# A change to a kernel

A Trainium2 kernel in Tile for eight cores. Each change is traced through the code before it is run; then its result is given, and at the end why.

## The inputs

From the reference program:

~~~python
kernel_name = 'mk_macaron_d1_jaxref_r8_4e8ae1'
~~~

The reference program's inputs, by name, type and shape, before any split over the cores:

~~~text
L0_attn_x: bfloat16 [4, 512, 128]
L0_attn_in_proj_w: bfloat16 [512, 128]
L0_attn_conv_w: bfloat16 [256, 1, 4]
L0_attn_conv_b: bfloat16 [256]
L0_attn_x_proj_w: bfloat16 [40, 256]
L0_attn_dt_proj_w: bfloat16 [256, 8]
L0_attn_dt_proj_b: bfloat16 [256]
L0_attn_A_log: bfloat16 [256, 16]
L0_attn_D: bfloat16 [256]
L0_attn_out_proj_w: bfloat16 [128, 256]
L0_ffn_gate_w: bfloat16 [8, 128]
L0_ffn_w1: bfloat16 [8, 512, 128]
L0_ffn_w2: bfloat16 [8, 128, 512]
L0_ffn_w3: bfloat16 [8, 512, 128]
~~~

## The kernel

This version passes the check below.

~~~python
import concourse.tile as tile
from concourse import mybir
import concourse.bass as bass
F32 = mybir.dt.float32
BF = mybir.dt.bfloat16
I32 = mybir.dt.int32
U32 = mybir.dt.uint32
AF = mybir.ActivationFunctionType
OP = mybir.AluOpType
AX = mybir.AxisListType
ALL8 = [list(range(8))]
def input_shard_spec():
    return {
        "L0_attn_x": (("core_a", "core_b"), "hbm", None),
        "L0_attn_A_log": ("hbm", None),
        "L0_attn_dt_proj_w": ("hbm", None),
        "L0_attn_dt_proj_b": ("hbm",),
        "L0_attn_D": ("hbm",),
    }
def kernel(tc, ins, outs):
    nc = tc.nc
    ins = {k: v[(slice(None),) * len(v.shape)] for k, v in ins.items()}
    V, S, G, T = nc.vector, nc.scalar, nc.gpsimd, nc.tensor
    with tc.sbuf_pool(name="w", bufs=1) as wp, tc.sbuf_pool(name="a", bufs=1) as ap, \
            tc.sbuf_pool(name="d", bufs=3) as dp, tc.psum_pool(name="ps", bufs=1) as ps:
        def pbank(tag="h", bufs=5, dt=F32, shape=(128, 512)):
            return ps.tile(list(shape), dt, name="ps_" + tag, tag=tag, bufs=bufs)
        x_bf = ap.tile([128, 2, 128], BF, name="x_bf")
        nc.scalar.dma_start(out=x_bf[:], in_=ins["L0_attn_x"].rearrange("b (j p) h -> p (b j) h", p=128))
        gw = wp.tile([8, 128], BF, name="gw")
        nc.scalar.dma_start(out=gw[:], in_=ins["L0_ffn_gate_w"])
        w1T = wp.tile([128, 8, 512], BF, name="w1T")
        w3T = wp.tile([128, 8, 512], BF, name="w3T")
        w2T = wp.tile([128, 8, 4, 128], BF, name="w2T")
        for e in range(8):
            nc.sync.dma_start_transpose(out=w1T[:, e:e + 1, :], in_=ins["L0_ffn_w1"][e])
            nc.sync.dma_start_transpose(out=w3T[:, e:e + 1, :], in_=ins["L0_ffn_w3"][e])
            nc.sync.dma_start_transpose(out=w2T[:, e], in_=ins["L0_ffn_w2"][e])
        ipT = wp.tile([128, 1, 512], BF, name="ipT")
        nc.sync.dma_start_transpose(out=ipT[:], in_=ins["L0_attn_in_proj_w"])
        opT = wp.tile([128, 2, 128], BF, name="opT")
        nc.sync.dma_start_transpose(out=opT[:], in_=ins["L0_attn_out_proj_w"])
        xpT = wp.tile([128, 2, 32], BF, name="xpT")
        nc.sync.dma_start_transpose(out=xpT[:], in_=ins["L0_attn_x_proj_w"][8:40])
        xp8 = wp.tile([8, 256], BF, name="xp8")
        nc.scalar.dma_start(out=xp8[:], in_=ins["L0_attn_x_proj_w"][0:8])
        dtw = wp.tile([128, 8], BF, name="dtw")
        nc.scalar.dma_start(out=dtw[:], in_=ins["L0_attn_dt_proj_w"])
        alog = wp.tile([16, 128], BF, name="alog")
        nc.scalar.dma_start(out=alog[:], in_=ins["L0_attn_A_log"].rearrange("(i d) s -> i (d s)", d=8))
        cwb = wp.tile([128, 1024], BF, name="cwb")
        nc.scalar.dma_start(out=cwb[:], in_=ins["L0_attn_conv_w"].rearrange("d o k -> (o d k)").partition_broadcast(128))
        vec = wp.tile([128, 4], BF, name="vec")
        nc.scalar.dma_start(out=vec[:, 0:2], in_=ins["L0_attn_conv_b"].rearrange("(c p) -> p c", p=128))
        nc.scalar.dma_start(out=vec[:, 2:3], in_=ins["L0_attn_dt_proj_b"].rearrange("(p o) -> p o", o=1))
        nc.scalar.dma_start(out=vec[:, 3:4], in_=ins["L0_attn_D"].rearrange("(p o) -> p o", o=1))
        pid_v = V.partition_id()
        b2 = V.snap((pid_v // 2) * 2)
        half = V.snap(pid_v % 2)
        idb = wp.tile([128, 128], BF, name="idb")
        idf = wp.tile([128, 128], F32, name="idf")
        G.memset(idf[:], 0.0)
        G.affine_select(out=idf[:], in_=idf[:], compare_op=OP.not_equal, fill=1.0, base=0,
                        pattern=[[-1, 128]], channel_multiplier=1)
        V.tensor_copy(idb[:], idf[:])
        iota8 = wp.tile([128, 8], F32, name="iota8")
        G.iota(iota8[:], pattern=[[1, 8]], base=0, channel_multiplier=0, allow_small_or_imprecise_dtypes=True)
        R = wp.tile([128, 16, 8, 16], BF, name="R")
        G.memset(R[:], 0.0)
        G.affine_select(out=R[:], in_=R[:], compare_op=OP.not_equal, fill=1.0, base=0,
                        pattern=[[-8, 16], [-1, 8], [0, 16]], channel_multiplier=1)
        E0 = wp.tile([128, 248], BF, name="E0")
        G.memset(E0[:], 1.0)
        G.affine_select(out=E0[:], in_=E0[:], compare_op=OP.is_ge, fill=0.0, base=16 * 120,
                        pattern=[[-16, 248]], channel_multiplier=1)
        G.affine_select(out=E0[:], in_=E0[:], compare_op=OP.is_ge, fill=0.0, base=15 - 16 * 120,
                        pattern=[[16, 248]], channel_multiplier=-1)
        vecf = wp.tile([128, 4], F32, name="vecf")
        V.tensor_copy(vecf[:], vec[:])
        x_f = ap.tile([128, 2, 128], F32, name="x_f")
        V.tensor_copy(x_f[:], x_bf[:])
        gps = pbank(tag="m", bufs=1, dt=BF, shape=(128, 8))
        T.transpose(gps[:], gw[:], idb[:8, :8])
        gT = wp.tile([128, 8], F32, name="gT")
        V.tensor_copy(gT[:], gps[:])
        def layernorm(xt, out):
            st = dp.tile([128, 2, 6], F32, name="st", tag="st")
            mv = dp.tile([128, 2, 2], F32, name="mv", tag="mv")
            for j in range(2):
                V.bn_stats(st[:, j, :], xt[:, j, :])
            for j in range(2):
                V.bn_aggr(mv[:, j, :], st[:, j, :])
            v = dp.tile([128, 2, 1], F32, name="v", tag="v")
            V.tensor_scalar(v[:], mv[:, :, 1:2], 1e-5, None, OP.add)
            yb = dp.tile([128, 2, 1], I32, name="yb", tag="yb")
            V.tensor_scalar(yb[:], v[:].bitcast(I32), 1, None, OP.logical_shift_right)
            yi = dp.tile([128, 2, 1], I32, name="yi", tag="yi")
            V.tensor_scalar(yi[:], yb[:], -1.0, 1597463007.0, OP.mult, OP.add)
            y = yi[:].bitcast(F32)
            for it in range(3):
                t1 = dp.tile([128, 2, 1], F32, name="t1", tag="t1")
                V.scalar_tensor_tensor(t1[:], y, -0.5, y, OP.mult, OP.mult)
                t2 = dp.tile([128, 2, 1], F32, name="t2", tag="t2")
                V.tensor_tensor(t2[:], t1[:], v[:], OP.mult)
                yn = dp.tile([128, 2, 1], F32, name="yn", tag="yn")
                V.scalar_tensor_tensor(yn[:], t2[:], 1.5, y, OP.add, OP.mult)
                y = yn[:]
            for j in range(2):
                V.tensor_scalar(out[:, j, :], xt[:, j, :], mv[:, j, 0:1], y[:, j, :], OP.subtract, OP.mult)
        def ffn(xt, xo, nm):
            xn = ap.tile([128, 2, 128], F32, name="xn", tag="xn")
            layernorm(xt, xn)
            xnT = ap.tile([128, 256], BF, name="xnT", tag="xnT")
            xnTf = ap.tile([128, 256], F32, name="xnTf", tag="xnTf")
            pt = pbank(tag="m", bufs=1)
            for j in range(2):
                T.transpose(pt[:, j * 128:(j + 1) * 128], xn[:, j, :], idf[:])
            S.copy(xnT[:], pt[:, :256])
            V.tensor_copy(xnTf[:], pt[:, :256])
            sp = pbank(tag="m", bufs=1, shape=(128, 2, 8))
            for j in range(2):
                T.matmul(sp[:, j, :], xnTf[:, j * 128:(j + 1) * 128], gT[:], start=True, stop=True)
            s = ap.tile([128, 2, 8], F32, name="s", tag="s")
            V.tensor_copy(s[:], sp[:])
            top = ap.tile([128, 2, 8], F32, name="top", tag="top")
            idx = ap.tile([128, 2, 8], U32, name="idx", tag="idx")
            for j in range(2):
                V.max(top[:, j, :], s[:, j, :])
                V.max_index(idx[:, j, :], top[:, j, :], s[:, j, :])
            idf2 = ap.tile([128, 2, 2], F32, name="idf2", tag="idf2")
            V.tensor_copy(idf2[:], idx[:, :, 0:2])
            SH = [128, 2, 2, 8]
            def kb(t):
                return t.rearrange("p j k -> p k j").unsqueeze(3).broadcast_to(SH)
            def eb(t):
                return t.unsqueeze(1).broadcast_to(SH)
            def g4(n):
                return ap.tile(SH, F32, name=n, tag="g_" + n)
            oh, d, fac, keep, th, num, den, ee = [g4(n) for n in ("oh", "d", "fac", "keep", "th", "num", "den", "ee")]
            V.tensor_tensor(oh[:], iota8[:].unsqueeze(1).unsqueeze(1).broadcast_to(SH), kb(idf2[:]), OP.is_equal)
            V.tensor_tensor(d[:], kb(top[:, :, 0:2]), eb(s[:]), OP.subtract)
            V.tensor_scalar(d[:], d[:], 0.0, None, OP.max)
            ab = ap.tile([128, 2, 8], F32, name="ab", tag="ab")
            V.scalar_tensor_tensor(ab[:], s[:], -1.0, s[:], OP.mult, OP.max)
            V.tensor_tensor(fac[:], kb(top[:, :, 0:2]), eb(ab[:]), OP.max)
            V.scalar_tensor_tensor(keep[:].rearrange("p k j e -> p (k j e)"), fac[:].rearrange("p k j e -> p (k j e)"),
                                   0.02, d[:].rearrange("p k j e -> p (k j e)"), OP.mult, OP.is_ge)
            V.scalar_tensor_tensor(keep[:, 1], oh[:, 0], 0.0, keep[:, 1], OP.is_equal, OP.mult)
            S.activation(th[:], d[:], AF.Tanh, scale=0.5)
            V.scalar_tensor_tensor(num[:].rearrange("p k j e -> p (k j e)"), th[:].rearrange("p k j e -> p (k j e)"),
                                   1.0, keep[:].rearrange("p k j e -> p (k j e)"), OP.subtract, OP.mult)
            V.tensor_scalar(den[:], th[:], 1.0, None, OP.add)
            V.reciprocal(den[:], den[:])
            V.tensor_tensor(ee[:], num[:], den[:], OP.mult)
            ssum = ap.tile([128, 2, 2], F32, name="ssum", tag="ssum")
            V.tensor_reduce(ssum[:], ee[:], AX.X, OP.add)
            V.reciprocal(ssum[:], ssum[:])
            wk = g4("wk")
            V.tensor_tensor(wk[:], oh[:], ssum[:].unsqueeze(3).broadcast_to(SH), OP.mult)
            wt = ap.tile([128, 2, 8], F32, name="wt", tag="wt")
            V.tensor_tensor(wt[:], wk[:, 0], wk[:, 1], OP.add)
            wb = ap.tile([128, 2, 8], BF, name="wb", tag="wb")
            V.tensor_scalar(wb[:], wt[:], -0.5, None, OP.mult)
            xw = ap.tile([128, 8, 256], BF, name="xw", tag="xw")
            for q in range(4):
                wps = pbank(shape=(128, 2, 2, 128))
                for k in range(2):
                    for j in range(2):
                        e = 2 * q + k
                        T.matmul(wps[:, k, j, :], wb[:, j, e:e + 1].broadcast_to([128, 128]), idb[:], start=True, stop=True)
                V.tensor_tensor(xw[:, 2 * q:2 * q + 2, :], wps[:].rearrange("p k j t -> p k (j t)"),
                                xnT[:].unsqueeze(1).broadcast_to([128, 2, 256]), OP.mult)
            ys = [pbank(tag="y", bufs=2, shape=(128, 128)) for _ in range(2)]
            for e in range(8):
                for g in range(2):
                    h1 = pbank(shape=(128, 2, 256))
                    h3 = pbank(shape=(128, 2, 256))
                    for k in range(2):
                        c = 2 * g + k
                        T.matmul(h1[:, k, :], w1T[:, e, c * 128:(c + 1) * 128], xnT[:], start=True, stop=True)
                    for k in range(2):
                        c = 2 * g + k
                        T.matmul(h3[:, k, :], w3T[:, e, c * 128:(c + 1) * 128], xw[:, e, :], start=True, stop=True)
                    s1 = dp.tile([128, 2, 256], BF, name="s1", tag="s1")
                    S.activation(s1[:], h1[:], AF.Silu)
                    hh = dp.tile([128, 2, 256], BF, name="hh", tag="hh")
                    V.tensor_tensor(hh[:], h3[:], s1[:], OP.mult)
                    for k in range(2):
                        c = 2 * g + k
                        for j in range(2):
                            T.matmul(ys[j][:], hh[:, k, j * 128:(j + 1) * 128], w2T[:, e, c, :],
                                     start=(e == 0 and c == 0), stop=(e == 7 and c == 3))
            for j in range(2):
                V.tensor_tensor(xo[:, j, :], ys[j][:], xt[:, j, :], OP.add)
        x1 = ap.tile([128, 2, 128], F32, name="x1")
        ffn(x_f, x1, "f1")
        wc = wp.tile([128, 4, 256], BF, name="wc")
        G.tensor_tensor(wc[:], ipT[:, 0, 0:256].unsqueeze(1).broadcast_to([128, 4, 256]),
                        cwb[:].rearrange("p (d k) -> p k d", k=4), OP.mult)
        wz = wp.tile([128, 128], BF, name="wz")
        V.tensor_copy(wz[:], ipT[:, 0, bass.ds(half * 128 + 256, 128)])
        dps = pbank(tag="m", bufs=1, dt=BF, shape=(8, 128))
        T.transpose(dps[:], dtw[:], idb[:])
        dtwT = wp.tile([8, 128], BF, name="dtwT")
        V.tensor_copy(dtwT[:], dps[:])
        wdt = wp.tile([128, 2, 128], BF, name="wdt")
        wps2 = pbank(tag="m", bufs=1, shape=(128, 2, 128))
        for c in range(2):
            T.matmul(wps2[:, c, :], xp8[:, c * 128:(c + 1) * 128], dtwT[:], start=True, stop=True)
        V.tensor_copy(wdt[:], wps2[:])
        wB = wp.tile([128, 2, 8, 16], BF, name="wB")
        wC = wp.tile([128, 2, 8, 16], BF, name="wC")
        G.tensor_copy(wB[:], xpT[:, :, 0:16].unsqueeze(2).broadcast_to([128, 2, 8, 16]))
        G.tensor_copy(wC[:], xpT[:, :, 16:32].unsqueeze(2).broadcast_to([128, 2, 8, 16]))
        aps = pbank(tag="m", bufs=1, dt=BF, shape=(128, 16))
        T.transpose(aps[:], alog[:], idb[:16, :16])
        An = wp.tile([128, 16], F32, name="An")
        S.activation(An[:], aps[:], AF.Exp)
        G.tensor_scalar(An[:], An[:], -1.0, None, OP.mult)
        dD = wp.tile([128, 128], BF, name="dD")
        G.tensor_scalar(dD[:], idb[:], vecf[:, 3:4], None, OP.mult)
        xn2 = ap.tile([128, 2, 128], BF, name="xn2")
        layernorm(x1, xn2)
        mine = ap.tile([128, 256], BF, name="mine")
        pt2 = pbank(tag="m", bufs=1, dt=BF, shape=(128, 256))
        for j in range(2):
            T.transpose(pt2[:, j * 128:(j + 1) * 128], xn2[:, j, :], idb[:])
        V.tensor_copy(mine[:], pt2[:])
        every = ap.tile([128, 8, 256], BF, name="every")
        with tc.collective(replica_groups=ALL8, shared_outs=[every[:]], sems=1) as cc:
            (recv,) = cc.sems
            n = cc.remote_dma_broadcast_einops(every[:], mine[:], remote_sem=recv, repeat="R p f -> S p R f")
            cc.wait_inc(recv, n, acquire=[every[:]])
        xin = ap.tile([128, 515], BF, name="xin")
        V.memset(xin[:, 0:3], 0.0)
        V.tensor_copy(xin[:, 3:515], every[:, bass.ds(b2, 2), :])
        u = ap.tile([128, 2, 512], BF, name="u")
        for c in range(2):
            up = pbank()
            for k in range(4):
                T.matmul(up[:], wc[:, k, c * 128:(c + 1) * 128], xin[:, k:k + 512], start=(k == 0), stop=(k == 3))
            S.activation(u[:, c, :], up[:], AF.Silu, bias=vecf[:, c:c + 1])
        zp = pbank()
        T.matmul(zp[:], wz[:], xin[:, 3:515], start=True, stop=True)
        sz = ap.tile([128, 512], BF, name="sz")
        S.activation(sz[:], zp[:], AF.Silu)
        uo = ap.tile([128, 512], BF, name="uo")
        V.tensor_copy(uo[:], u[:, bass.ds(half, 1), :])
        dtp = pbank()
        for c in range(2):
            T.matmul(dtp[:], wdt[:, c, :], u[:, c, :], start=(c == 0), stop=(c == 1))
        dt_ = ap.tile([128, 512], BF, name="dt_")
        S.activation(dt_[:], dtp[:], AF.Softplus, bias=vecf[:, 2:3])
        dtu = ap.tile([128, 512], BF, name="dtu")
        V.tensor_tensor(dtu[:], dt_[:], uo[:], OP.mult)
        Br = ap.tile([128, 512], BF, name="Br")
        Cr = ap.tile([128, 512], BF, name="Cr")
        for w_, o_ in ((wB, Br), (wC, Cr)):
            bp = pbank()
            for c in range(2):
                T.matmul(bp[:], w_[:, c].rearrange("p a b -> p (a b)"), u[:, c, :], start=(c == 0), stop=(c == 1))
            V.tensor_copy(o_[:], bp[:])
        yp = pbank(tag="y", bufs=2)
        T.matmul(yp[:], dD[:], uo[:], start=True, stop=False)
        for i in range(16):
            Ri = R[:, i].rearrange("p a b -> p (a b)")
            p1 = pbank()
            T.matmul(p1[:], Ri, dt_[:], start=True, stop=True)
            p2 = pbank()
            T.matmul(p2[:], Ri, dtu[:], start=True, stop=True)
            dA = dp.tile([128, 512], F32, name="dA", tag="dA")
            S.activation(dA[:], p1[:], AF.Exp, scale=An[:, i:i + 1])
            dx = dp.tile([128, 512], BF, name="dx", tag="dx")
            S.copy(dx[:], p2[:])
            dB = dp.tile([128, 512], BF, name="dB", tag="dB")
            G.tensor_tensor(dB[:], dx[:], Br[:], OP.mult)
            hs = dp.tile([128, 512], BF, name="hs", tag="hs")
            V.tensor_tensor_scan(hs[:], dA[:], dB[:], 0.0, OP.mult, OP.add)
            hC = dp.tile([128, 512], BF, name="hC", tag="hC")
            V.tensor_tensor(hC[:], hs[:], Cr[:], OP.mult)
            T.matmul(yp[:], E0[:, 120 - 8 * i:248 - 8 * i], hC[:], start=False, stop=(i == 15))
        yg = ap.tile([128, 512], BF, name="yg")
        V.tensor_tensor(yg[:], yp[:], sz[:], OP.mult)
        yall = ap.tile([128, 8, 512], BF, name="yall")
        with tc.collective(replica_groups=ALL8, shared_outs=[yall[:]], sems=1) as cc:
            (recv,) = cc.sems
            n = cc.remote_dma_broadcast_einops(yall[:], yg[:], remote_sem=recv, repeat="R p f -> S p R f")
            cc.wait_inc(recv, n, acquire=[yall[:]])
        yo = ap.tile([128, 2, 256], BF, name="yo")
        V.tensor_copy(yo[:], yall[:, bass.ds(b2, 2), bass.ds(half * 256, 256)])
        x2 = ap.tile([128, 2, 128], F32, name="x2")
        for j in range(2):
            op_ = pbank(shape=(128, 128))
            for c in range(2):
                T.matmul(op_[:], yo[:, c, j * 128:(j + 1) * 128], opT[:, c, :], start=(c == 0), stop=(c == 1))
            V.tensor_tensor(x2[:, j, :], op_[:], x1[:, j, :], OP.add)
        x3 = ap.tile([128, 2, 128], BF, name="x3")
        ffn(x2, x3, "f2")
        fin = ap.tile([128, 8, 256], BF, name="fin")
        with tc.collective(replica_groups=ALL8, shared_outs=[fin[:]], sems=1) as cc:
            (recv,) = cc.sems
            n = cc.remote_dma_broadcast_einops(fin[:], x3[:].rearrange("p j h -> p (j h)"), remote_sem=recv, repeat="R p f -> S p R f")
            cc.wait_inc(recv, n, acquire=[fin[:]])
        nc.sync.dma_start(out=outs[0][:, :, :].rearrange("b s h -> (b s) h").rearrange("(r j p) h -> p (r j) h", j=2, p=128),
                          in_=fin[:].rearrange("p r (j h) -> p (r j) h", j=2))
~~~

## The check

Each version is built for the chip and then run in the instruction-level simulator with its race detector on. The run must end, and the outputs must be finite and agree with the reference within bounds. A version can fail by a data race, a semaphore race, a deadlock, NaN or inf, wrong values, a read of memory that it has not written, or a refusal by the build. The simulator fills memory that was never written with NaN and refuses most reads of bytes that still belong to an earlier tile. Tile gives a tile its slot at its first write; tiles of one tag take their slots in the order in which the code first writes them, while other ready work may be reordered; a deadlock over slots is found when the kernel is built.

## Change 1, to the kernel above

~~~diff
--- before.py
+++ after.py
@@ -9,9 +9,10 @@
 OP = mybir.AluOpType
 AX = mybir.AxisListType
 ALL8 = [list(range(8))]
+SEGS = [(0, 512)]
 def input_shard_spec():
     return {
-        "L0_attn_x": (("core_a", "core_b"), "hbm", None),
+        "L0_attn_x": (("core_a", "core_b"), None, None),
         "L0_attn_A_log": ("hbm", None),
         "L0_attn_dt_proj_w": ("hbm", None),
         "L0_attn_dt_proj_b": ("hbm",),
@@ -25,29 +26,35 @@
             tc.sbuf_pool(name="d", bufs=3) as dp, tc.psum_pool(name="ps", bufs=1) as ps:
         def pbank(tag="h", bufs=5, dt=F32, shape=(128, 512)):
             return ps.tile(list(shape), dt, name="ps_" + tag, tag=tag, bufs=bufs)
-        x_bf = ap.tile([128, 2, 128], BF, name="x_bf")
-        nc.scalar.dma_start(out=x_bf[:], in_=ins["L0_attn_x"].rearrange("b (j p) h -> p (b j) h", p=128))
+        def mbank(dt=F32, shape=(128, 512)):
+            return pbank(tag="m", bufs=1, dt=dt, shape=shape)
+        xall = ap.tile([128, 2, 2, 128], BF, name="xall")
+        nc.scalar.dma_start(out=xall[:].rearrange("p j h c -> p (j h) c"),
+                            in_=ins["L0_attn_x"].rearrange("b (q p) c -> p (b q) c", p=128))
         gw = wp.tile([8, 128], BF, name="gw")
         nc.scalar.dma_start(out=gw[:], in_=ins["L0_ffn_gate_w"])
-        w1T = wp.tile([128, 8, 512], BF, name="w1T")
-        w3T = wp.tile([128, 8, 512], BF, name="w3T")
-        w2T = wp.tile([128, 8, 4, 128], BF, name="w2T")
-        for e in range(8):
-            nc.sync.dma_start_transpose(out=w1T[:, e:e + 1, :], in_=ins["L0_ffn_w1"][e])
-            nc.sync.dma_start_transpose(out=w3T[:, e:e + 1, :], in_=ins["L0_ffn_w3"][e])
-            nc.sync.dma_start_transpose(out=w2T[:, e], in_=ins["L0_ffn_w2"][e])
-        ipT = wp.tile([128, 1, 512], BF, name="ipT")
-        nc.sync.dma_start_transpose(out=ipT[:], in_=ins["L0_attn_in_proj_w"])
-        opT = wp.tile([128, 2, 128], BF, name="opT")
-        nc.sync.dma_start_transpose(out=opT[:], in_=ins["L0_attn_out_proj_w"])
-        xpT = wp.tile([128, 2, 32], BF, name="xpT")
-        nc.sync.dma_start_transpose(out=xpT[:], in_=ins["L0_attn_x_proj_w"][8:40])
+        w1T = wp.tile([128, 1, 4096], BF, name="w1T")
+        w3T = wp.tile([128, 1, 4096], BF, name="w3T")
+        w2T = wp.tile([128, 4, 1024], BF, name="w2T")
+        w1f = ins["L0_ffn_w1"].rearrange("e f h -> (e f) h")
+        w3f = ins["L0_ffn_w3"].rearrange("e f h -> (e f) h")
+        w2f = ins["L0_ffn_w2"].rearrange("e h f -> (e h) f")
+        for a, b in ((0, 1), (1, 4), (4, 8)):
+            nc.sync.dma_start_transpose(out=w1T[:, :, a * 512:b * 512], in_=w1f[a * 512:b * 512])
+            nc.sync.dma_start_transpose(out=w3T[:, :, a * 512:b * 512], in_=w3f[a * 512:b * 512])
+            nc.sync.dma_start_transpose(out=w2T[:, :, a * 128:b * 128], in_=w2f[a * 128:b * 128])
+        alog = wp.tile([128, 16], BF, name="alog")
+        nc.scalar.dma_start(out=alog[:], in_=ins["L0_attn_A_log"])
+        ipn = wp.tile([128, 4, 128], BF, name="ipn")
+        nc.scalar.dma_start(out=ipn[:], in_=ins["L0_attn_in_proj_w"].rearrange("(c p) h -> p c h", p=128))
+        opn = wp.tile([128, 256], BF, name="opn")
+        nc.scalar.dma_start(out=opn[:], in_=ins["L0_attn_out_proj_w"])
+        xpn = wp.tile([32, 256], BF, name="xpn")
+        nc.scalar.dma_start(out=xpn[:], in_=ins["L0_attn_x_proj_w"][8:40])
         xp8 = wp.tile([8, 256], BF, name="xp8")
         nc.scalar.dma_start(out=xp8[:], in_=ins["L0_attn_x_proj_w"][0:8])
         dtw = wp.tile([128, 8], BF, name="dtw")
         nc.scalar.dma_start(out=dtw[:], in_=ins["L0_attn_dt_proj_w"])
-        alog = wp.tile([16, 128], BF, name="alog")
-        nc.scalar.dma_start(out=alog[:], in_=ins["L0_attn_A_log"].rearrange("(i d) s -> i (d s)", d=8))
         cwb = wp.tile([128, 1024], BF, name="cwb")
         nc.scalar.dma_start(out=cwb[:], in_=ins["L0_attn_conv_w"].rearrange("d o k -> (o d k)").partition_broadcast(128))
         vec = wp.tile([128, 4], BF, name="vec")
@@ -57,249 +64,296 @@
         pid_v = V.partition_id()
         b2 = V.snap((pid_v // 2) * 2)
         half = V.snap(pid_v % 2)
+        oth = V.snap(1 - half)
+        pid_g = G.partition_id()
+        ghalf = G.snap(pid_g % 2)
+        goth = G.snap(1 - ghalf)
         idb = wp.tile([128, 128], BF, name="idb")
         idf = wp.tile([128, 128], F32, name="idf")
         G.memset(idf[:], 0.0)
         G.affine_select(out=idf[:], in_=idf[:], compare_op=OP.not_equal, fill=1.0, base=0,
                         pattern=[[-1, 128]], channel_multiplier=1)
-        V.tensor_copy(idb[:], idf[:])
+        G.tensor_copy(idb[:], idf[:])
         iota8 = wp.tile([128, 8], F32, name="iota8")
         G.iota(iota8[:], pattern=[[1, 8]], base=0, channel_multiplier=0, allow_small_or_imprecise_dtypes=True)
+        x_f = ap.tile([128, 2, 128], F32, name="x_f")
+        V.tensor_copy(x_f[:].unsqueeze(2), xall[:, :, bass.ds(half, 1), :])
+        gps = mbank(dt=BF, shape=(128, 8))
+        T.transpose(gps[:], gw[:], idb[:8, :8])
+        gT = wp.tile([128, 8], F32, name="gT")
+        V.tensor_copy(gT[:], gps[:])
+        def layernorm(xt, out, js):
+            n = len(js)
+            st = dp.tile([128, n, 6], F32, name="st", tag="st")
+            mv = dp.tile([128, n, 2], F32, name="mv", tag="mv")
+            for k, j in enumerate(js):
+                V.bn_stats(st[:, k, :], xt[:, j, :])
+            for k, j in enumerate(js):
+                V.bn_aggr(mv[:, k, :], st[:, k, :])
+            v = dp.tile([128, n, 1], F32, name="v", tag="v")
+            V.tensor_scalar(v[:], mv[:, :, 1:2], 1e-5, None, OP.add)
+            yb = dp.tile([128, n, 1], I32, name="yb", tag="yb")
+            V.tensor_scalar(yb[:], v[:].bitcast(I32), 1, None, OP.logical_shift_right)
+            yi = dp.tile([128, n, 1], I32, name="yi", tag="yi")
+            V.tensor_scalar(yi[:], yb[:], -1.0, 1597463007.0, OP.mult, OP.add)
+            y = yi[:].bitcast(F32)
+            for it in range(2):
+                t1 = dp.tile([128, n, 1], F32, name="t1", tag="t1")
+                V.scalar_tensor_tensor(t1[:], y, -0.5, y, OP.mult, OP.mult)
+                t2 = dp.tile([128, n, 1], F32, name="t2", tag="t2")
+                V.tensor_tensor(t2[:], t1[:], v[:], OP.mult)
+                yn = dp.tile([128, n, 1], F32, name="yn", tag="yn")
+                V.scalar_tensor_tensor(yn[:], t2[:], 1.5, y, OP.add, OP.mult)
+                y = yn[:]
+            for k, j in enumerate(js):
+                V.tensor_scalar(out[:, j, :], xt[:, j, :], mv[:, k, 0:1], y[:, k, :], OP.subtract, OP.mult)
+        def prep(xt, xn, xnT, xnTf, wt, js):
+            n, j0 = len(js), js[0]
+            jl = slice(j0, j0 + n)
+            layernorm(xt, xn, js)
+            pt = mbank(shape=(128, n, 128))
+            for k, j in enumerate(js):
+                T.transpose(pt[:, k, :], xn[:, j, :], idf[:])
+            S.copy(xnT[:, jl, :], pt[:])
+            V.tensor_copy(xnTf[:, jl, :], pt[:])
+            sp = mbank(shape=(128, n, 8))
+            for k, j in enumerate(js):
+                T.matmul(sp[:, k, :], xnTf[:, j, :], gT[:], start=True, stop=True)
+            def tl(name, shape, dt=F32):
+                return dp.tile([128] + list(shape), dt, name=name, tag="g_" + name, bufs=2)
+            s = tl("s", (n, 8))
+            V.tensor_copy(s[:], sp[:])
+            top = tl("top", (n, 8))
+            idx = tl("idx", (n, 8), U32)
+            for k in range(n):
+                V.max(top[:, k, :], s[:, k, :])
+            for k in range(n):
+                V.max_index(idx[:, k, :], top[:, k, :], s[:, k, :])
+            SH = [128, n, 2, 8]
+            idxf = tl("idxf", (n, 2))
+            G.tensor_copy(idxf[:], idx[:, :, 0:2])
+            oh = tl("oh", (n, 2, 8))
+            for k in range(n):
+                G.tensor_tensor(oh[:, k], iota8[:].unsqueeze(1).broadcast_to([128, 2, 8]),
+                                idxf[:, k, :].unsqueeze(2).broadcast_to([128, 2, 8]), OP.is_equal)
+            tk = top[:, :, 0:2].unsqueeze(3).broadcast_to(SH)
+            d = tl("d", (n, 2, 8))
+            V.tensor_tensor(d[:], tk, top[:].unsqueeze(2).broadcast_to(SH), OP.subtract)
+            th = tl("th", (n, 2, 8))
+            S.activation(th[:], d[:], AF.Tanh, scale=0.5)
+            ab = tl("ab", (n, 8))
+            V.scalar_tensor_tensor(ab[:], top[:], -1.0, top[:], OP.mult, OP.max)
+            fac = tl("fac", (n, 2, 8))
+            V.tensor_tensor(fac[:], tk, ab[:].unsqueeze(2).broadcast_to(SH), OP.max)
+            keep = tl("keep", (n, 2, 8))
+            V.scalar_tensor_tensor(keep[:], fac[:], 0.02, d[:], OP.mult, OP.is_ge)
+            V.memset(keep[:, :, 1, 0:1], 0.0)
+            num = tl("num", (n, 2, 8))
+            V.scalar_tensor_tensor(num[:], th[:], 1.0, keep[:], OP.subtract, OP.mult)
+            den = tl("den", (n, 2, 8))
+            V.tensor_scalar(den[:], th[:], 1.0, -0.5, OP.add, OP.mult)
+            V.reciprocal(den[:], den[:])
+            ee = tl("ee", (n, 2, 8))
+            V.tensor_tensor(ee[:], num[:], den[:], OP.mult)
+            ssum = tl("ssum", (n, 2))
+            V.tensor_reduce(ssum[:], ee[:], AX.X, OP.add)
+            V.reciprocal(ssum[:], ssum[:])
+            wk = tl("wk", (n, 2, 8))
+            V.tensor_tensor(wk[:], oh[:], ssum[:].unsqueeze(3).broadcast_to(SH), OP.mult)
+            V.tensor_tensor(wt[:, jl, :], wk[:, :, 0, :], wk[:, :, 1, :], OP.add)
+        def unit(e, j, xnT, wt, acc_in, acc_out, on_pool):
+            h1 = pbank()
+            h3 = pbank()
+            for c in range(4):
+                T.matmul(h1[:, c * 128:(c + 1) * 128], w1T[:, 0, e * 512 + c * 128:e * 512 + (c + 1) * 128],
+                         xnT[:, j, :], start=True, stop=True)
+            for c in range(4):
+                T.matmul(h3[:, c * 128:(c + 1) * 128], w3T[:, 0, e * 512 + c * 128:e * 512 + (c + 1) * 128],
+                         xnT[:, j, :], start=True, stop=True)
+            s1 = dp.tile([128, 512], BF, name="s1", tag="s1")
+            S.activation(s1[:], h1[:], AF.Silu)
+            hh = dp.tile([128, 512], BF, name="hh", tag="hh")
+            if on_pool:
+                t3 = dp.tile([128, 512], BF, name="t3", tag="t3")
+                S.copy(t3[:], h3[:])
+                G.tensor_tensor(hh[:], t3[:], s1[:], OP.mult)
+            else:
+                V.tensor_tensor(hh[:], h3[:], s1[:], OP.mult)
+            y = pbank(tag="y", bufs=2, shape=(128, 128))
+            for c in range(4):
+                T.matmul(y[:], hh[:, c * 128:(c + 1) * 128], w2T[:, c, e * 128:(e + 1) * 128],
+                         start=(c == 0), stop=(c == 3))
+            V.scalar_tensor_tensor(acc_out, y[:], wt[:, j, e:e + 1], acc_in, OP.mult, OP.add)
+        def ffn_bufs():
+            xn = ap.tile([128, 2, 128], F32, name="xn", tag="xn", bufs=2)
+            xnT = ap.tile([128, 2, 128], BF, name="xnT", tag="xnT", bufs=2)
+            xnTf = ap.tile([128, 2, 128], F32, name="xnTf", tag="xnTf", bufs=2)
+            wt = ap.tile([128, 2, 8], F32, name="wt", tag="wt", bufs=2)
+            return xn, xnT, xnTf, wt
+        x1 = ap.tile([128, 2, 128], F32, name="x1")
+        fb = ffn_bufs()
+        prep(x_f, *fb, [0, 1])
+        for e in range(8):
+            for j in range(2):
+                unit(e, j, fb[1], fb[3], (x_f if e == 0 else x1)[:, j, :], x1[:, j, :], (2 * e + j) % 3 == 2)
+        vecf = wp.tile([128, 4], F32, name="vecf")
+        V.tensor_copy(vecf[:, 0:1], vec[:, bass.ds(half, 1)])
+        V.tensor_copy(vecf[:, 1:2], vec[:, bass.ds(oth, 1)])
+        V.tensor_copy(vecf[:, 2:4], vec[:, 2:4])
         R = wp.tile([128, 16, 8, 16], BF, name="R")
         G.memset(R[:], 0.0)
         G.affine_select(out=R[:], in_=R[:], compare_op=OP.not_equal, fill=1.0, base=0,
                         pattern=[[-8, 16], [-1, 8], [0, 16]], channel_multiplier=1)
+        An = wp.tile([128, 16], F32, name="An")
+        S.activation(An[:], alog[:], AF.Exp)
+        Ab = wp.tile([128, 16], BF, name="Ab")
+        G.tensor_scalar(Ab[:], An[:], -1.0, None, OP.mult)
+        RA = wp.tile([128, 16, 8, 16], BF, name="RA")
+        G.tensor_tensor(RA[:].rearrange("p i a s -> p (i a) s"), R[:].rearrange("p i a s -> p (i a) s"),
+                        Ab[:].unsqueeze(1).broadcast_to([128, 128, 16]), OP.mult)
         E0 = wp.tile([128, 248], BF, name="E0")
         G.memset(E0[:], 1.0)
         G.affine_select(out=E0[:], in_=E0[:], compare_op=OP.is_ge, fill=0.0, base=16 * 120,
                         pattern=[[-16, 248]], channel_multiplier=1)
         G.affine_select(out=E0[:], in_=E0[:], compare_op=OP.is_ge, fill=0.0, base=15 - 16 * 120,
                         pattern=[[16, 248]], channel_multiplier=-1)
-        vecf = wp.tile([128, 4], F32, name="vecf")
-        V.tensor_copy(vecf[:], vec[:])
-        x_f = ap.tile([128, 2, 128], F32, name="x_f")
-        V.tensor_copy(x_f[:], x_bf[:])
-        gps = pbank(tag="m", bufs=1, dt=BF, shape=(128, 8))
-        T.transpose(gps[:], gw[:], idb[:8, :8])
-        gT = wp.tile([128, 8], F32, name="gT")
-        V.tensor_copy(gT[:], gps[:])
-        def layernorm(xt, out):
-            st = dp.tile([128, 2, 6], F32, name="st", tag="st")
-            mv = dp.tile([128, 2, 2], F32, name="mv", tag="mv")
-            for j in range(2):
-                V.bn_stats(st[:, j, :], xt[:, j, :])
-            for j in range(2):
-                V.bn_aggr(mv[:, j, :], st[:, j, :])
-            v = dp.tile([128, 2, 1], F32, name="v", tag="v")
-            V.tensor_scalar(v[:], mv[:, :, 1:2], 1e-5, None, OP.add)
-            yb = dp.tile([128, 2, 1], I32, name="yb", tag="yb")
-            V.tensor_scalar(yb[:], v[:].bitcast(I32), 1, None, OP.logical_shift_right)
-            yi = dp.tile([128, 2, 1], I32, name="yi", tag="yi")
-            V.tensor_scalar(yi[:], yb[:], -1.0, 1597463007.0, OP.mult, OP.add)
-            y = yi[:].bitcast(F32)
-            for it in range(3):
-                t1 = dp.tile([128, 2, 1], F32, name="t1", tag="t1")
-                V.scalar_tensor_tensor(t1[:], y, -0.5, y, OP.mult, OP.mult)
-                t2 = dp.tile([128, 2, 1], F32, name="t2", tag="t2")
-                V.tensor_tensor(t2[:], t1[:], v[:], OP.mult)
-                yn = dp.tile([128, 2, 1], F32, name="yn", tag="yn")
-                V.scalar_tensor_tensor(yn[:], t2[:], 1.5, y, OP.add, OP.mult)
-                y = yn[:]
-            for j in range(2):
-                V.tensor_scalar(out[:, j, :], xt[:, j, :], mv[:, j, 0:1], y[:, j, :], OP.subtract, OP.mult)
-        def ffn(xt, xo, nm):
-            xn = ap.tile([128, 2, 128], F32, name="xn", tag="xn")
-            layernorm(xt, xn)
-            xnT = ap.tile([128, 256], BF, name="xnT", tag="xnT")
-            xnTf = ap.tile([128, 256], F32, name="xnTf", tag="xnTf")
-            pt = pbank(tag="m", bufs=1)
-            for j in range(2):
-                T.transpose(pt[:, j * 128:(j + 1) * 128], xn[:, j, :], idf[:])
-            S.copy(xnT[:], pt[:, :256])
-            V.tensor_copy(xnTf[:], pt[:, :256])
-            sp = pbank(tag="m", bufs=1, shape=(128, 2, 8))
-            for j in range(2):
-                T.matmul(sp[:, j, :], xnTf[:, j * 128:(j + 1) * 128], gT[:], start=True, stop=True)
-            s = ap.tile([128, 2, 8], F32, name="s", tag="s")
-            V.tensor_copy(s[:], sp[:])
-            top = ap.tile([128, 2, 8], F32, name="top", tag="top")
-            idx = ap.tile([128, 2, 8], U32, name="idx", tag="idx")
-            for j in range(2):
-                V.max(top[:, j, :], s[:, j, :])
-                V.max_index(idx[:, j, :], top[:, j, :], s[:, j, :])
-            idf2 = ap.tile([128, 2, 2], F32, name="idf2", tag="idf2")
-            V.tensor_copy(idf2[:], idx[:, :, 0:2])
-            SH = [128, 2, 2, 8]
-            def kb(t):
-                return t.rearrange("p j k -> p k j").unsqueeze(3).broadcast_to(SH)
-            def eb(t):
-                return t.unsqueeze(1).broadcast_to(SH)
-            def g4(n):
-                return ap.tile(SH, F32, name=n, tag="g_" + n)
-            oh, d, fac, keep, th, num, den, ee = [g4(n) for n in ("oh", "d", "fac", "keep", "th", "num", "den", "ee")]
-            V.tensor_tensor(oh[:], iota8[:].unsqueeze(1).unsqueeze(1).broadcast_to(SH), kb(idf2[:]), OP.is_equal)
-            V.tensor_tensor(d[:], kb(top[:, :, 0:2]), eb(s[:]), OP.subtract)
-            V.tensor_scalar(d[:], d[:], 0.0, None, OP.max)
-            ab = ap.tile([128, 2, 8], F32, name="ab", tag="ab")
-            V.scalar_tensor_tensor(ab[:], s[:], -1.0, s[:], OP.mult, OP.max)
-            V.tensor_tensor(fac[:], kb(top[:, :, 0:2]), eb(ab[:]), OP.max)
-            V.scalar_tensor_tensor(keep[:].rearrange("p k j e -> p (k j e)"), fac[:].rearrange("p k j e -> p (k j e)"),
-                                   0.02, d[:].rearrange("p k j e -> p (k j e)"), OP.mult, OP.is_ge)
-            V.scalar_tensor_tensor(keep[:, 1], oh[:, 0], 0.0, keep[:, 1], OP.is_equal, OP.mult)
-            S.activation(th[:], d[:], AF.Tanh, scale=0.5)
-            V.scalar_tensor_tensor(num[:].rearrange("p k j e -> p (k j e)"), th[:].rearrange("p k j e -> p (k j e)"),
-                                   1.0, keep[:].rearrange("p k j e -> p (k j e)"), OP.subtract, OP.mult)
-            V.tensor_scalar(den[:], th[:], 1.0, None, OP.add)
-            V.reciprocal(den[:], den[:])
-            V.tensor_tensor(ee[:], num[:], den[:], OP.mult)
-            ssum = ap.tile([128, 2, 2], F32, name="ssum", tag="ssum")
-            V.tensor_reduce(ssum[:], ee[:], AX.X, OP.add)
-            V.reciprocal(ssum[:], ssum[:])
-            wk = g4("wk")
-            V.tensor_tensor(wk[:], oh[:], ssum[:].unsqueeze(3).broadcast_to(SH), OP.mult)
-            wt = ap.tile([128, 2, 8], F32, name="wt", tag="wt")
-            V.tensor_tensor(wt[:], wk[:, 0], wk[:, 1], OP.add)
-            wb = ap.tile([128, 2, 8], BF, name="wb", tag="wb")
-            V.tensor_scalar(wb[:], wt[:], -0.5, None, OP.mult)
-            xw = ap.tile([128, 8, 256], BF, name="xw", tag="xw")
-            for q in range(4):
-                wps = pbank(shape=(128, 2, 2, 128))
-                for k in range(2):
-                    for j in range(2):
-                        e = 2 * q + k
-                        T.matmul(wps[:, k, j, :], wb[:, j, e:e + 1].broadcast_to([128, 128]), idb[:], start=True, stop=True)
-                V.tensor_tensor(xw[:, 2 * q:2 * q + 2, :], wps[:].rearrange("p k j t -> p k (j t)"),
-                                xnT[:].unsqueeze(1).broadcast_to([128, 2, 256]), OP.mult)
-            ys = [pbank(tag="y", bufs=2, shape=(128, 128)) for _ in range(2)]
-            for e in range(8):
-                for g in range(2):
-                    h1 = pbank(shape=(128, 2, 256))
-                    h3 = pbank(shape=(128, 2, 256))
-                    for k in range(2):
-                        c = 2 * g + k
-                        T.matmul(h1[:, k, :], w1T[:, e, c * 128:(c + 1) * 128], xnT[:], start=True, stop=True)
-                    for k in range(2):
-                        c = 2 * g + k
-                        T.matmul(h3[:, k, :], w3T[:, e, c * 128:(c + 1) * 128], xw[:, e, :], start=True, stop=True)
-                    s1 = dp.tile([128, 2, 256], BF, name="s1", tag="s1")
-                    S.activation(s1[:], h1[:], AF.Silu)
-                    hh = dp.tile([128, 2, 256], BF, name="hh", tag="hh")
-                    V.tensor_tensor(hh[:], h3[:], s1[:], OP.mult)
-                    for k in range(2):
-                        c = 2 * g + k
-                        for j in range(2):
-                            T.matmul(ys[j][:], hh[:, k, j * 128:(j + 1) * 128], w2T[:, e, c, :],
-                                     start=(e == 0 and c == 0), stop=(e == 7 and c == 3))
-            for j in range(2):
-                V.tensor_tensor(xo[:, j, :], ys[j][:], xt[:, j, :], OP.add)
-        x1 = ap.tile([128, 2, 128], F32, name="x1")
-        ffn(x_f, x1, "f1")
-        wc = wp.tile([128, 4, 256], BF, name="wc")
-        G.tensor_tensor(wc[:], ipT[:, 0, 0:256].unsqueeze(1).broadcast_to([128, 4, 256]),
-                        cwb[:].rearrange("p (d k) -> p k d", k=4), OP.mult)
-        wz = wp.tile([128, 128], BF, name="wz")
-        V.tensor_copy(wz[:], ipT[:, 0, bass.ds(half * 128 + 256, 128)])
-        dps = pbank(tag="m", bufs=1, dt=BF, shape=(8, 128))
+        ipT = wp.tile([128, 4, 128], BF, name="ipT")
+        tp = mbank(dt=BF)
+        for c in range(4):
+            T.transpose(tp[:, c * 128:(c + 1) * 128], ipn[:, c, :], idb[:])
+        S.copy(ipT[:].rearrange("p c f -> p (c f)"), tp[:])
+        opT = wp.tile([128, 2, 128], BF, name="opT")
+        tp = mbank(dt=BF)
+        for c in range(2):
+            T.transpose(tp[:, c * 128:(c + 1) * 128], opn[:, c * 128:(c + 1) * 128], idb[:])
+        S.copy(opT[:].rearrange("p c f -> p (c f)"), tp[:, 0:256])
+        xpT = wp.tile([128, 2, 32], BF, name="xpT")
+        tp = mbank(dt=BF)
+        for c in range(2):
+            T.transpose(tp[:, c * 32:(c + 1) * 32], xpn[:, c * 128:(c + 1) * 128], idb[:32, :32])
+        S.copy(xpT[:].rearrange("p c f -> p (c f)"), tp[:, 0:64])
+        own = (ghalf, goth)
+        wc = wp.tile([128, 4, 2, 128], BF, name="wc")
+        wB = wp.tile([128, 2, 8, 16], BF, name="wB")
+        wC = wp.tile([128, 2, 8, 16], BF, name="wC")
+        for c in range(2):
+            for k in range(4):
+                G.tensor_tensor(wc[:, k, c, :].unsqueeze(1), ipT[:, bass.ds(own[c], 1), :],
+                                cwb[:].rearrange("p (c d k) -> p k c d", k=4, c=2)[:, k, bass.ds(own[c], 1), :], OP.mult)
+            G.tensor_copy(wB[:, c], xpT[:, bass.ds(own[c], 1), 0:16].broadcast_to([128, 8, 16]))
+            G.tensor_copy(wC[:, c], xpT[:, bass.ds(own[c], 1), 16:32].broadcast_to([128, 8, 16]))
+        wz = wp.tile([128, 1, 128], BF, name="wz")
+        G.tensor_copy(wz[:], ipT[:, bass.ds(ghalf + 2, 1), :])
+        dps = mbank(dt=BF, shape=(8, 128))
         T.transpose(dps[:], dtw[:], idb[:])
         dtwT = wp.tile([8, 128], BF, name="dtwT")
-        V.tensor_copy(dtwT[:], dps[:])
+        S.copy(dtwT[:], dps[:])
         wdt = wp.tile([128, 2, 128], BF, name="wdt")
-        wps2 = pbank(tag="m", bufs=1, shape=(128, 2, 128))
+        wps2 = mbank(shape=(128, 2, 128))
         for c in range(2):
             T.matmul(wps2[:, c, :], xp8[:, c * 128:(c + 1) * 128], dtwT[:], start=True, stop=True)
-        V.tensor_copy(wdt[:], wps2[:])
-        wB = wp.tile([128, 2, 8, 16], BF, name="wB")
-        wC = wp.tile([128, 2, 8, 16], BF, name="wC")
-        G.tensor_copy(wB[:], xpT[:, :, 0:16].unsqueeze(2).broadcast_to([128, 2, 8, 16]))
-        G.tensor_copy(wC[:], xpT[:, :, 16:32].unsqueeze(2).broadcast_to([128, 2, 8, 16]))
-        aps = pbank(tag="m", bufs=1, dt=BF, shape=(128, 16))
-        T.transpose(aps[:], alog[:], idb[:16, :16])
-        An = wp.tile([128, 16], F32, name="An")
-        S.activation(An[:], aps[:], AF.Exp)
-        G.tensor_scalar(An[:], An[:], -1.0, None, OP.mult)
+        V.tensor_copy(wdt[:, 0:1, :], wps2[:, bass.ds(half, 1), :])
+        V.tensor_copy(wdt[:, 1:2, :], wps2[:, bass.ds(oth, 1), :])
         dD = wp.tile([128, 128], BF, name="dD")
         G.tensor_scalar(dD[:], idb[:], vecf[:, 3:4], None, OP.mult)
         xn2 = ap.tile([128, 2, 128], BF, name="xn2")
-        layernorm(x1, xn2)
-        mine = ap.tile([128, 256], BF, name="mine")
-        pt2 = pbank(tag="m", bufs=1, dt=BF, shape=(128, 256))
-        for j in range(2):
-            T.transpose(pt2[:, j * 128:(j + 1) * 128], xn2[:, j, :], idb[:])
-        V.tensor_copy(mine[:], pt2[:])
-        every = ap.tile([128, 8, 256], BF, name="every")
-        with tc.collective(replica_groups=ALL8, shared_outs=[every[:]], sems=1) as cc:
-            (recv,) = cc.sems
-            n = cc.remote_dma_broadcast_einops(every[:], mine[:], remote_sem=recv, repeat="R p f -> S p R f")
-            cc.wait_inc(recv, n, acquire=[every[:]])
+        mine = ap.tile([128, 2, 128], BF, name="mine")
+        every = ap.tile([128, 2, 8, 128], BF, name="every")
         xin = ap.tile([128, 515], BF, name="xin")
         V.memset(xin[:, 0:3], 0.0)
-        V.tensor_copy(xin[:, 3:515], every[:, bass.ds(b2, 2), :])
+        def exchange(dst, src, pattern="R p f -> S p R f"):
+            with tc.collective(replica_groups=ALL8, shared_outs=[dst], sems=1) as cc:
+                (recv,) = cc.sems
+                n = cc.remote_dma_broadcast_einops(dst, src, remote_sem=recv, repeat=pattern)
+                cc.wait_inc(recv, n, acquire=[dst])
+        def warm(src, n):
+            wpst = pbank(tag="y", bufs=2)
+            for _ in range(n):
+                T.matmul(wpst[:], idb[:], src, start=True, stop=True)
+        for j in range(2):
+            layernorm(x1, xn2, [j])
+            pt2 = mbank(dt=BF, shape=(128, 128))
+            T.transpose(pt2[:], xn2[:, j, :], idb[:])
+            V.tensor_copy(mine[:, j, :], pt2[:])
+            exchange(every[:, j], mine[:, j, :])
+            V.tensor_copy(xin[:, 3 + 256 * j:259 + 256 * j].rearrange("p (r t) -> p r t", r=2),
+                          every[:, j, bass.ds(b2, 2), :])
         u = ap.tile([128, 2, 512], BF, name="u")
-        for c in range(2):
-            up = pbank()
-            for k in range(4):
-                T.matmul(up[:], wc[:, k, c * 128:(c + 1) * 128], xin[:, k:k + 512], start=(k == 0), stop=(k == 3))
-            S.activation(u[:, c, :], up[:], AF.Silu, bias=vecf[:, c:c + 1])
-        zp = pbank()
-        T.matmul(zp[:], wz[:], xin[:, 3:515], start=True, stop=True)
         sz = ap.tile([128, 512], BF, name="sz")
-        S.activation(sz[:], zp[:], AF.Silu)
-        uo = ap.tile([128, 512], BF, name="uo")
-        V.tensor_copy(uo[:], u[:, bass.ds(half, 1), :])
-        dtp = pbank()
-        for c in range(2):
-            T.matmul(dtp[:], wdt[:, c, :], u[:, c, :], start=(c == 0), stop=(c == 1))
         dt_ = ap.tile([128, 512], BF, name="dt_")
-        S.activation(dt_[:], dtp[:], AF.Softplus, bias=vecf[:, 2:3])
         dtu = ap.tile([128, 512], BF, name="dtu")
-        V.tensor_tensor(dtu[:], dt_[:], uo[:], OP.mult)
         Br = ap.tile([128, 512], BF, name="Br")
         Cr = ap.tile([128, 512], BF, name="Cr")
-        for w_, o_ in ((wB, Br), (wC, Cr)):
-            bp = pbank()
+        yg = ap.tile([128, 512], BF, name="yg")
+        def pre(t0, n):
+            sl = slice(t0, t0 + n)
+            zp = pbank(shape=(128, n))
+            T.matmul(zp[:], wz[:, 0, :], xin[:, 3 + t0:3 + t0 + n], start=True, stop=True)
+            S.activation(sz[:, sl], zp[:], AF.Silu)
             for c in range(2):
-                T.matmul(bp[:], w_[:, c].rearrange("p a b -> p (a b)"), u[:, c, :], start=(c == 0), stop=(c == 1))
-            V.tensor_copy(o_[:], bp[:])
-        yp = pbank(tag="y", bufs=2)
-        T.matmul(yp[:], dD[:], uo[:], start=True, stop=False)
-        for i in range(16):
-            Ri = R[:, i].rearrange("p a b -> p (a b)")
-            p1 = pbank()
-            T.matmul(p1[:], Ri, dt_[:], start=True, stop=True)
-            p2 = pbank()
-            T.matmul(p2[:], Ri, dtu[:], start=True, stop=True)
-            dA = dp.tile([128, 512], F32, name="dA", tag="dA")
-            S.activation(dA[:], p1[:], AF.Exp, scale=An[:, i:i + 1])
-            dx = dp.tile([128, 512], BF, name="dx", tag="dx")
-            S.copy(dx[:], p2[:])
-            dB = dp.tile([128, 512], BF, name="dB", tag="dB")
-            G.tensor_tensor(dB[:], dx[:], Br[:], OP.mult)
-            hs = dp.tile([128, 512], BF, name="hs", tag="hs")
-            V.tensor_tensor_scan(hs[:], dA[:], dB[:], 0.0, OP.mult, OP.add)
-            hC = dp.tile([128, 512], BF, name="hC", tag="hC")
-            V.tensor_tensor(hC[:], hs[:], Cr[:], OP.mult)
-            T.matmul(yp[:], E0[:, 120 - 8 * i:248 - 8 * i], hC[:], start=False, stop=(i == 15))
-        yg = ap.tile([128, 512], BF, name="yg")
-        V.tensor_tensor(yg[:], yp[:], sz[:], OP.mult)
-        yall = ap.tile([128, 8, 512], BF, name="yall")
-        with tc.collective(replica_groups=ALL8, shared_outs=[yall[:]], sems=1) as cc:
-            (recv,) = cc.sems
-            n = cc.remote_dma_broadcast_einops(yall[:], yg[:], remote_sem=recv, repeat="R p f -> S p R f")
-            cc.wait_inc(recv, n, acquire=[yall[:]])
-        yo = ap.tile([128, 2, 256], BF, name="yo")
-        V.tensor_copy(yo[:], yall[:, bass.ds(b2, 2), bass.ds(half * 256, 256)])
+                up = pbank(shape=(128, n))
+                for k in range(4):
+                    T.matmul(up[:], wc[:, k, c, :], xin[:, k + t0:k + t0 + n], start=(k == 0), stop=(k == 3))
+                S.activation(u[:, c, sl], up[:], AF.Silu, bias=vecf[:, c:c + 1])
+            dtp = pbank(shape=(128, n))
+            for c in range(2):
+                T.matmul(dtp[:], wdt[:, c, :], u[:, c, sl], start=(c == 0), stop=(c == 1))
+            S.activation(dt_[:, sl], dtp[:], AF.Softplus, bias=vecf[:, 2:3])
+            V.tensor_tensor(dtu[:, sl], dt_[:, sl], u[:, 0, sl], OP.mult)
+            for w_, o_ in ((wB, Br), (wC, Cr)):
+                bp = pbank(shape=(128, n))
+                for c in range(2):
+                    T.matmul(bp[:], w_[:, c].rearrange("p a b -> p (a b)"), u[:, c, sl], start=(c == 0), stop=(c == 1))
+                V.tensor_copy(o_[:, sl], bp[:])
+        def scan(t0, n):
+            sl = slice(t0, t0 + n)
+            yp = pbank(tag="y", bufs=2, shape=(128, n))
+            T.matmul(yp[:], dD[:], u[:, 0, sl], start=True, stop=False)
+            for i in range(16):
+                p1 = pbank()
+                T.matmul(p1[:], RA[:, i].rearrange("p a b -> p (a b)"), dt_[:, sl], start=True, stop=True)
+                p2 = pbank()
+                T.matmul(p2[:], R[:, i].rearrange("p a b -> p (a b)"), dtu[:, sl], start=True, stop=True)
+                dA = dp.tile([128, 512], F32, name="dA", tag="dA", bufs=4)
+                S.activation(dA[:], p1[:], AF.Exp)
+                dB = dp.tile([128, 512], BF, name="dB", tag="dB", bufs=4)
+                if i == 0:
+                    V.tensor_tensor(dB[:], p2[:], Br[:, sl], OP.mult)
+                else:
+                    dx = dp.tile([128, 512], BF, name="dx", tag="dx", bufs=4)
+                    S.copy(dx[:], p2[:])
+                    G.tensor_tensor(dB[:], dx[:], Br[:, sl], OP.mult)
+                hs = dp.tile([128, 512], BF, name="hs", tag="hs")
+                V.tensor_tensor_scan(hs[:], dA[:], dB[:], 0.0, OP.mult, OP.add)
+                hC = dp.tile([128, 512], BF, name="hC", tag="hC")
+                (G if i in (4, 8, 12) else V).tensor_tensor(hC[:], hs[:], Cr[:, sl], OP.mult)
+                T.matmul(yp[:], E0[:, 120 - 8 * i:248 - 8 * i], hC[:], start=False, stop=(i == 15))
+            return yp
+        warm(mine[:].rearrange("p j t -> p (j t)").unsqueeze(1).broadcast_to([128, 2, 256]), 12)
+        pre(0, 512)
+        yp = scan(0, 512)
+        for j in range(2):
+            sl = slice(256 * j, 256 * j + 256)
+            V.tensor_tensor(yg[:, sl], yp[:, sl], sz[:, sl], OP.mult)
+        yall = ap.tile([128, 2, 8, 256], BF, name="yall")
+        yo = ap.tile([128, 2, 2, 128], BF, name="yo")
         x2 = ap.tile([128, 2, 128], F32, name="x2")
+        x3 = ap.tile([128, 2, 128], BF, name="x3")
+        fb = ffn_bufs()
         for j in range(2):
+            exchange(yall[:, j], yg[:, 256 * j:256 * j + 256])
+            if j == 0:
+                warm(yg[:], 14)
+            V.tensor_copy(yo[:, j], yall[:, j, bass.ds(b2, 2), bass.ds(half * 128, 128)])
             op_ = pbank(shape=(128, 128))
             for c in range(2):
-                T.matmul(op_[:], yo[:, c, j * 128:(j + 1) * 128], opT[:, c, :], start=(c == 0), stop=(c == 1))
+                T.matmul(op_[:], yo[:, j, c, :], opT[:, c, :], start=(c == 0), stop=(c == 1))
             V.tensor_tensor(x2[:, j, :], op_[:], x1[:, j, :], OP.add)
-        x3 = ap.tile([128, 2, 128], BF, name="x3")
-        ffn(x2, x3, "f2")
-        fin = ap.tile([128, 8, 256], BF, name="fin")
-        with tc.collective(replica_groups=ALL8, shared_outs=[fin[:]], sems=1) as cc:
-            (recv,) = cc.sems
-            n = cc.remote_dma_broadcast_einops(fin[:], x3[:].rearrange("p j h -> p (j h)"), remote_sem=recv, repeat="R p f -> S p R f")
-            cc.wait_inc(recv, n, acquire=[fin[:]])
-        nc.sync.dma_start(out=outs[0][:, :, :].rearrange("b s h -> (b s) h").rearrange("(r j p) h -> p (r j) h", j=2, p=128),
-                          in_=fin[:].rearrange("p r (j h) -> p (r j) h", j=2))
+            prep(x2, *fb, [j])
+        fin = ap.tile([128, 2, 8, 128], BF, name="fin")
+        ov = outs[0][:, :, :].rearrange("b (j h p) c -> j p (b h) c", j=2, h=2)
+        for j in range(2):
+            for e in range(8):
+                unit(e, j, fb[1], fb[3], x2[:, j, :], (x3 if e == 7 else x2)[:, j, :], e % 3 == 1)
+            exchange(fin[:, j], x3[:, j, :])
+            nc.sync.dma_start(out=ov[j], in_=fin[:, j])
~~~

### Trace

1. Hunks in order.
 - Spec: `L0_attn_x` loses its "hbm" split on dim 1. `SEGS` is added and unused.
 - Loads: `x_bf` becomes `xall`. Weight transposes are batched as (0,1), (1,4), (4,8). `ipn`, `opn` and `xpn` become plain loads, and `alog` loses its rearrange.
 - Registers: `oth`, `ghalf`, `goth`. The `idb` copy moves to GpSimd.
 - `layernorm(js)` runs two Newton steps. `prep` is the router on sorted scores. `unit` is one expert on one 128-token block, with PSUM tags h (5) and y (2).
 - Mamba weights: PE transposes through m, channels in own-half-first order, and `RA`.
 - Exchanges are split in two by j. `warm`, `pre` and `scan` are new, and dA, dB and dx get 4 slots.
 - Tail: `yall`, `x2`, `x3` and `fin` per j, with the output view `ov`.

2. Do the tokens still line up? Each core now holds b=1 and 512 tokens, so `(q p)` gives q=4=(j h), and `xall[:, :, bass.ds(half, 1), :]` takes tokens j*256+half*128+p.
 - `every[:, j, bass.ds(b2, 2), :]` places r=0 (half 0) and then r=1 at columns 3+256j to 258+256j. For j=0 that is 3..258 and for j=1 it is 259..514, so all of 3..514 is written and 0..2 come from the memset.
 - `yo[:, j]` takes `yall[:, j, b2.., half*128..+128]` from a 256-token block. These are the same tokens as `x1[:, j]`. Alignment holds.

3. Transposed weights. Row e*512+c*128+m of `w1f` lands at that column of `w1T`, and `unit` reads `e * 512 + c * 128`. `w2f[a*128:b*128]`, (rows, 512), goes to `[128, 4, rows]`, read as `w2T[:, c, e*128:(e+1)*128]`. For e=0 this is columns 0..127, for e=3 it is 384..511, and for e=7 it is 896..1023. All are covered by the three batches. They are 2-byte, issued from SP and written to SBUF, as the Trainium skill's DMA page requires of a transpose. Row counts are multiples of 16.

4. Router. `top` holds all eight scores in sorted order, so sums over `top` equal sums over experts. `V.memset(keep[:, :, 1, 0:1], 0.0)` drops the first choice, as `oh[:, 0]` did.
 - Sign: num=(th-1)*keep and den=-0.5(th+1), so ee=2e^-d. The reciprocal sum then carries 0.5/sum, which equals the old -0.5 times -1/sum.
 - The clamp of d at 0 is gone, so at k=1, position 0, d=top1-top0 is negative. Can th+1 reach zero there, giving 0*inf? That needs tanh(d/2) to round to -1, a gap of roughly 17 between the two best scores. The input scales are not printed; for ordinary gate weights on normalised tokens the gap is a few units. A small residual risk remains.

5. Operand legality in the router. `G.tensor_copy(idxf...)` and the GpSimd `oh` comparisons read SBUF only. The `scalar_tensor_tensor` calls on keep and num now pass whole contiguous `[128,n,2,8]` tiles, where the old code flattened them. Is that too many dimensions? The Trainium skill does not give this instruction's pattern depth. All three operands are dense, so they fold to one run. This is a slight build risk.

6. `unit`. h1 gets four separate start/stop matmuls in disjoint 128-column pieces of one bank. The Trainium skill's PSUM page says `first_mm` clears bits, not data, so finished pieces survive. y accumulates c=0..3 alone in its bank.
 - The final `scalar_tensor_tensor` reads one PSUM tensor, an SBUF [128,1] scalar and the accumulator, updated in place at identical addresses.
 - e=0 starts from `x_f` (later `x2`), and e=7 of the second pass writes `x3` in bf16. When `on_pool`, GpSimd reads `t3`, an SBUF copy, never PSUM.

7. Slots. Tags h 5, m 1 and y 2 total eight banks, each tile at most 2 KiB.
 - On m: tp is copied out before the next tp, dps before wps2, and pt before sp. No holder waits on a later m tile.
 - On y: the units finish, `wpst` is written and never read, then `yp` holds one slot through 16 steps with no other y tile in between. The second `warm` uses the other slot. For i=0, 7 and 15, p1 and p2 are each freed by one consumer chain that needs no later h tile.
 - g_ tags have 2 slots over three `prep` calls; the third reuses the slot of a finished first pass. No cycle appears.

8. Own-first channel order. `wc[:, k, c]`, `wB`, `wC`, `wdt` and vecf columns 0 and 1 all index own then other, so u[:, 0] is the core's own half. dtu and the D term read `u[:, 0, sl]`. `wz` takes chunk 2+ghalf, which matches the old offset 256+half*128. The order is consistent.

9. `RA` is R times -exp(A_log) at [p, s], so p1 = A*dt at row (a, s), and `S.activation(dA[:], p1[:], AF.Exp)` needs no scale. A rounds to bf16, under 0.4% relative, comparable to the existing bf16 dt_. Two Newton steps leave an error near 5e-6, common to all scores of a token, so routing order does not move. Accuracy looks safe.

10. `warm`: the moving operand is `[128,2,256]` against a `[128,512]` output. Both have 512 columns in one bank. `mine` was fully written by both j trips, and `yg` by both halves before the exchanges. The results go unused, and Tile orders the release.

11. Exchanges. Each call has its own `recv`, a disjoint slice `every[:, j]`, `yall[:, j]` or `fin[:, j]`, and an acquire on that slice before the read. Writes to `x3[:, 1]` do not touch the source `x3[:, 0]`. Semaphore sharing closes with `sems=1` per block.

12. Output view: `"b (j h p) c -> j p (b h) c"`. b steps 65536 elements, while h covers 2*16384=32768, so (b h) is not one uniform stride. Does the view refuse to merge? An access pattern holds one step and count per dim, so this depends on whether the builder keeps such a group split. The printed code does not show it, and the Trainium skill does not say. If accepted, fin's r=2b+h maps to the right rows. This is the largest build doubt, but an unseen rule cannot carry the verdict.

13. Weighing. Values, slots, PSUM use and collectives close. The open points rank as the (b h) grouping, then pattern ranks, then tanh saturation. The riskiest new access within the dataflow is the split `every` read, closed by `cc.wait_inc(recv, n, acquire=[dst])`. The forecast is a pass, with a build refusal as the main alternative.

Verdict before the run: it passes the check (chance of passing: 69 in 100).

### Result

The version was refused by the build.

~~~text
AssertionError: tensor_tensor on nc.gpsimd: is_equal with in0 dt.float32, in1 dt.float32 and out dt.float32 has no Pool-engine datapath: with a floating-point out the Pool engine runs only pow, or add, subtract and mult on floating-point inputs (neuron-cc: NCC_IBIR766 "the Pool engine only supports pow/add/subtract/mult for float TensorTensor", or NCC_IXCG966 / NCC_IXCG083 when in0 is a 32- or 64-bit integer); use nc.vector.tensor_tensor
~~~

## Trying a fix

The message refuses a `tensor_tensor` on `nc.gpsimd`: op `is_equal`, both inputs and the output float32. With a floating-point output the Pool engine runs only pow, or add, subtract and mult. The call is `G.tensor_tensor(oh[:, k], iota8[:]..., idxf[:, k, :]..., OP.is_equal)` in `prep`; `iota8`, `idxf` and `oh` are all F32. The old code made this comparison with `V.tensor_tensor`; the change moved it to `G`. Step 5 asked only whether the operands lie in SBUF, not whether the engine has the operation. As written, the call needs an engine whose `tensor_tensor` compares floats, so it goes to `V`, as the message advises. The other `G.tensor_tensor` calls (`RA`, `wc`, `hh`, `dB`, `hC`) all use `OP.mult` on BF tiles. The `idxf` conversion is a copy and stays on GpSimd.

~~~diff
--- before.py
+++ after.py
@@ -135,5 +135,5 @@
             oh = tl("oh", (n, 2, 8))
             for k in range(n):
-                G.tensor_tensor(oh[:, k], iota8[:].unsqueeze(1).broadcast_to([128, 2, 8]),
+                V.tensor_tensor(oh[:, k], iota8[:].unsqueeze(1).broadcast_to([128, 2, 8]),
                                 idxf[:, k, :].unsqueeze(2).broadcast_to([128, 2, 8]), OP.is_equal)
             tk = top[:, :, 0:2].unsqueeze(3).broadcast_to(SH)
~~~

The passing kernel ran the same float comparison on the Vector engine, and the operands, shapes and tiles stay as they are. `oh` still depends on `idxf` and feeds `wk`, so no slot count or space total changes. The refusal came inside the first `prep`, so the build has not yet traced the later lines. The main risk is a second refusal hidden behind it, first of all the `(b h)` grouping in `ov`, whose strides do not merge. Chance of passing: 66 in 100.

The patched version was refused by the build.

~~~text
ValueError: Grouped output dimensions ["b", "h"] are not adjacent in the input
~~~

### A second try, on top of the first

The first fault is gone: the `is_equal` refusal no longer shows, and one that it hid does. The message names the grouped dimensions `b` and `h` as not adjacent in the input. They stand so in `ov`, `"b (j h p) c -> j p (b h) c"`: the input order is b, j, h, p, c, so `j` lies between. With four batches of 512 rows, `b` steps 65536 elements and `h` 16384 over a count of 2, which is no single step. Step 12 named this doubt. The old view grouped adjacent `r j`; change 1 brought in the new one. A repair must keep `b` and `h` apart on the output and split `fin`, whose r is 2b+h, likewise. One DMA per `h` keeps each side at partition, b and c. The group `(b q)` of the `xall` load is adjacent.

~~~diff
--- before.py
+++ after.py
@@ -352,8 +352,10 @@
             prep(x2, *fb, [j])
         fin = ap.tile([128, 2, 8, 128], BF, name="fin")
-        ov = outs[0][:, :, :].rearrange("b (j h p) c -> j p (b h) c", j=2, h=2)
+        ov = outs[0][:, :, :].rearrange("b (j h p) c -> j h p b c", j=2, h=2)
         for j in range(2):
             for e in range(8):
                 unit(e, j, fb[1], fb[3], x2[:, j, :], (x3 if e == 7 else x2)[:, j, :], e % 3 == 1)
             exchange(fin[:, j], x3[:, j, :])
-            nc.sync.dma_start(out=ov[j], in_=fin[:, j])
+            fj = fin[:, j].rearrange("p (b h) c -> p h b c", h=2)
+            for h in range(2):
+                nc.sync.dma_start(out=ov[j, h], in_=fj[:, h])
~~~

No output group remains, so the refused rule has nothing to act on. For each `j` and `h`, both sides are 128 by 4 by 128, and row j*256+h*128+p of batch b receives `fin[p, j, 2b+h]`. Four stores replace two, each still after the acquire on its slice, with disjoint destinations. The tracing up to `ov` is now known to pass. What remains is scheduling, the split exchanges and the numbers, none of which has run yet. Chance of passing: 70 in 100.

The patched version passed the check.

The run confirms that the float comparison is accepted on VectorE and that the output view builds with `b` and `h` apart; values and ordering pass too, though the patched version was not run on a chip. Both faults are cured. Given up are the one-hot comparison's place on GpSimd and the single output DMA per `j`. The other `G.tensor_tensor` calls use `OP.mult`, so none needs mending.

## Why change 1 failed

Two rules of the build decide the case; each comes from its message. A GpSimd `tensor_tensor` must use an operation that the Pool engine has for its dtypes, and a comparison with a floating-point output is not one. In the starting kernel the comparison was issued on VectorE, which protected it.

A group in the output pattern of `rearrange` must join dimensions that are adjacent in the input, that is, that together make a single step; `b` and `h`, with `j` of size 2 between them, do not. The starting kernel's output view grouped `(r j)` from `(r j p)`, where they are neighbours, and that protected it. Change 1's token order `(j h p)` puts `j` between `b` and `h`, and its view `ov` groups `(b h)` over it. The first fault stopped the build earlier, in the first `prep`, and hid this one.

On a chip. The build refuses this version, so no program exists and nothing reaches a chip.

The trace in hindsight. Step 5 went wrong. It named "the GpSimd `oh` comparisons" and passed them because they "read SBUF only". That tests the memory rule, and assumes without checking that the Pool engine runs `is_equal` on floats. The diff showed the warning: `V.tensor_tensor(oh[:], ..., OP.is_equal)` became `G.tensor_tensor(..., OP.is_equal)`, with F32 on all three operands. Step 5 should have left the operation open, as it did pattern depth.

Step 12 was right to rank the `(b h)` grouping as the largest build doubt: the second run refused it. Its stride count is right too, and its row mapping survives in the patched version. It then held that an unseen rule could not carry the verdict, and step 13 forecast a pass at 69 in 100, too high with two refusals in the code.

Step 4's unclamped first-choice term stays in the patched version, which passed the check's values; that says nothing of other inputs.

To carry over. When a change moves a `tensor_tensor` from VectorE to GpSimd, check the operation together with the input and output dtypes, as well as the memory: with a floating-point output, comparisons such as `is_equal` are refused there, and what the engine runs is pow, or add, subtract and mult on float inputs. When a change rewrites a `rearrange`, check that the dimensions each output group joins together make a single step: `b` and `h`, with `j` between them, do not.
